# A change to a kernel

A Trainium2 kernel in raw Bass. Each change is traced through the code before it is run; then its result is given, and at the end why.

## The inputs

From the reference program:

~~~python
kernel_name = 'mk_gps_d2_gnn_r16_2d9c27'
~~~

The reference program's inputs, by name, type and shape:

~~~text
x: float32 [625, 1024]
src: int32 [20625]
dst: int32 [20625]
edge_type_8: int32 [20625]
L0_gnn_weight: float32 [8, 1024, 1024]
L0_gnn_root: float32 [1024, 1024]
L0_gnn_bias: float32 [1024]
L0_gnn_w_gate: float32 [2048, 1024]
L0_gnn_b_gate: float32 [1024]
L0_mix_W_qkv: float32 [3072, 1024]
L0_mix_b_qkv: float32 [3072]
L0_mix_W_proj: float32 [1024, 1024]
L0_mix_b_proj: float32 [1024]
L0_mix_proj_mat: float32 [64, 64]
L0_ffn_ln_g: float32 [1024]
L0_ffn_ln_b: float32 [1024]
L0_ffn_w1: float32 [256, 1024]
L0_ffn_w2: float32 [1024, 256]
L1_gnn_W: float32 [1024, 1024]
L1_gnn_b: float32 [1024]
L1_mix_Wq: float32 [1024, 1024]
L1_mix_bq: float32 [1024]
L1_mix_Wk: float32 [1024, 1024]
L1_mix_bk: float32 [1024]
L1_mix_Wv: float32 [1024, 1024]
L1_mix_bv: float32 [1024]
L1_mix_Wo: float32 [1024, 1024]
L1_mix_bo: float32 [1024]
L1_mix_P: float32 [64, 64]
L1_ffn_Wg_s: float32 [128, 1024]
L1_ffn_Wu_s: float32 [128, 1024]
L1_ffn_Wd_s: float32 [1024, 128]
L1_ffn_Wg: float32 [8, 128, 1024]
L1_ffn_Wu: float32 [8, 128, 1024]
L1_ffn_Wd: float32 [8, 1024, 128]
L1_ffn_Wr: float32 [8, 1024]
L1_ffn_rb: float32 [8]
~~~

## The kernel

This version passes the check below. Parts that the changes do not touch are left out, as marked.

~~~python
import itertools
import numpy as np
import concourse.bass as bass
from concourse import mybir
from concourse.alu_op_type import AluOpType as ALU
F32 = mybir.dt.float32
F32R = mybir.dt.float32r
F16 = mybir.dt.float16
BF16 = mybir.dt.bfloat16
I32 = mybir.dt.int32
I16 = mybir.dt.int16
U16 = mybir.dt.uint16
ACT = mybir.ActivationFunctionType
AX = mybir.AxisListType
NODES, D = 625, 1024
P, T = 125, 5
KT = D // 128
# ... lines 18 to 24 left out
NEXP = 8
HID = 128
FFN0 = 256
NP2 = 626
C1, C2 = 500, 125
# ... lines 30 to 41 left out
def build(nc, a, out):
    PE, DVE, ALE, POOL, SP = nc.tensor, nc.vector, nc.scalar, nc.gpsimd, nc.sync
    sems = {}
    def S(name):
        if name not in sems:
            sems[name] = nc.alloc_semaphore(name)
        return sems[name]
# ... lines 49 to 54 left out
    def at(name, shape, dt, offset):
        return nc.alloc_sbuf_tensor_at(name, shape, dt, offset=offset)
    R_STREAM = region(NST * 2048 + 2 * NSL * 2048)
    R_XT = region(2 * KT * NP2 * 4)
    R_A = region(50176)
    R_XN = region(2 * T * D * 2)
    R_NAT = region(T * D * 4)
    R_RING = region(T * 2048)
    R_EXTRA = region(20480)
# ... lines 64 to 73 left out
    nat = at("nat", [P, T, D], F32, R_NAT)
    ring = at("ring", [P, T, 512], F32, R_RING)
    ps = nc.alloc_psum_tensor("ps", [128, 8, 512], F32)
# ... lines 77 to 83 left out
    ident = const("ident", [128, 128], F32)
    ident16 = const("ident16", [128, 128], BF16)
# ... lines 86 to 102 left out
    mv = small("mv", [P, T, 2], F32)
    va = small("va", [P, T], F32)
    rs = small("rs", [P, T], F32)
    t5 = small("t5", [P, T], F32)
    dis = small("dis", [P, T], F32)
    r_first, r_first1, m_first = (small(n, [P, T], F32) for n in ("r_first", "r_first1", "m_first"))
# ... lines 109 to 116 left out
    qs = small("qs", [128, 1], F32)
# ... lines 118 to 129 left out
    def sig(ins, name):
        ins.then_inc(S(name), 1)
        return (name, nxt(name))
    def dma(dst, src, name, eng=None):
        (eng or ALE).dma_start(dst, src).then_inc(S(name), 16)
# ... lines 135 to 138 left out
    def wait(eng, *marks):
        for name, v in marks:
            eng.wait_ge(S(name), v)
# ... lines 142 to 163 left out
    def load_x(eng, m):
        eng.dma_start(nat[:, m, :], a["x"][m * P:(m + 1) * P, :]).then_inc(S(f"ld_x{m}"), 16)
# ... lines 166 to 173 left out
    for nm, dst in (("src", ed_src), ("dst", ed_dst), ("typ", ed_typ)):
        SP.dma_start(dst[:], a[nm].rearrange("(p c) -> p c", c=EC)).then_inc(S("ld_edges"), 16)
# ... lines 176 to 202 left out
    def split_chunk(c, q, turn):
        POOL.wait_ge(S(f"landed{q % NST}"), 16 * turn)
# ... lines 205 to 224 left out
    for g in range(G_PRE0):
        for m in range(T):
            POOL.wait_ge(S("bank_free"), (g + 1) * T + m + 1)
# ... lines 228 to 246 left out
    def split_act(c):
        ALE.wait_ge(S(f"landed{c % NST}"), 16 * (c // NST + 1))
        ALE.wait_ge(S("w_used"), c + 1)
        ALE.activation(w_hi[:, c % NSL, :], w_stage[:, c % NST, :], ACT.Copy).then_inc(S("hi_done"), 1)
# ... lines 251 to 254 left out
    PE.sem_inc(S("w_used"), NSL)
# ... lines 256 to 265 left out
    DVE.sem_inc(S("bank_free"), T)
# ... lines 267 to 282 left out
    def newton_after(mark):
        wait(DVE, mark)
        newton_rsqrt()
    def three(dst, l_hi, l_lo, r_hi, r_lo, first, last):
        PE.matmul(dst, l_hi, r_hi, start=first, stop=False)
        PE.matmul(dst, l_hi, r_lo, start=False, stop=False)
        return PE.matmul(dst, l_lo, r_hi, start=False, stop=last)
    def dense_pe(g, c0, g0, extra_wait=None, between=None, freed=(1, 2, 3, 4, 5)):
        for k in range(KT):
# ... lines 292 to 294 left out
            for m in range(T):
                if k == 0:
                    PE.wait_ge(S("bank_free"), (g + g0) * T + freed[m])
# ... lines 298 to 305 left out
    def dense_pe_rows(g, c0, g0):
        for m in range(T):
            PE.wait_ge(S("bank_free"), (g + g0) * T + m + 1)
# ... lines 309 to 319 left out
    def dense_turned(g, c0, g0, turned_before, between):
        for s in range(KT):
            b = s // 2
            PE.wait_ge(S("split_done"), NST + c0 + g * KT + s + 1)
            if s % 2 == 0:
                PE.wait_ge(S("bank_free"), (g + g0) * T + (5 if turned_before else 4) if b == 1 else
# ... lines 326 to 341 left out
    def dense_part(c0, g0, rows, behind):
        for k in range(KT):
            PE.wait_ge(S("split_done"), NST + c0 + k + 1)
            for m in rows:
                if k == 0:
                    PE.wait_ge(S("bank_free"), g0 * T + m + 1)
                last = three(ps[0:P, m, :], xt_hi[:, k, m * P:(m + 1) * P], xt_lo[:, k, m * P:(m + 1) * P],
                             w_hi[:, k, :], w_lo[:, k, :], k == 0, k == KT - 1)
                if m == T - 1:
                    last.then_inc(S("w_used"), 1)
                elif k == KT - 1:
                    last.then_inc(S("bank_full"), 1)
            behind(k)
# ... lines 355 to 359 left out
    def dense_to_pre(groups, bias0, side):
        c0, g0 = done["chunks"], done["groups"]
        tag = f"pre{g0}"
        bias_p = at("bias_" + tag, [P, 512], F32, R_EXTRA)
        def load_bias(g):
            ALE.wait_ge(S("bank_free"), (g + g0) * T + T)
            r = bias0 + L0_ORDER[g]
            ALE.dma_start(bias_p[:], a["bias"][r:r + 1, :].to_broadcast([P, 512])).then_inc(S("b" + tag), 16)
# ... lines 368 to 370 left out
        def evacuate(g):
            DVE.wait_ge(S("b" + tag), 16 * g + 16)
            for m in range(T):
# ... lines 374 to 376 left out
                DVE.tensor_tensor(ring[:, m, :], ps[0:P, m, :], bias_p[:], ALU.add).then_inc(S("bank_free"), 1)
        def evacuate_half(g, b, h):
            if (b, h) == (0, 0):
                ALE.wait_ge(S("bank_free"), (g + 1) * T)
# ... lines 381 to 383 left out
            elif h == 0 or b == 3:
# ... lines 385 to 387 left out
            hn = min(hn, NODES - h0)
            t_ = ALE.activation(ring_t[:, b, h0:h0 + hn], ps[:, 2 * (b % 2) + h, 0:hn], ACT.Identity,
                                bias=bias_t[:, L0_ORDER[g] - 4, b:b + 1])
            if h == 1 or b == 3:
                t_.then_inc(S("bank_free"), 1)
# ... lines 393 to 409 left out
    def first_stats(m):
        DVE.wait_ge(S(f"ld_x{m}"), 16)
        stats_tile(nat, m)
        DVE.drain()
        DVE.bn_aggr(mv[:, m, :], stats[:, m, :, :])
        DVE.drain()
        DVE.tensor_scalar(va[:, m:m + 1], mv[:, m, 1:2], 1e-5, None, ALU.add)
        DVE.drain().then_inc(S("x_var"), 1)
    def newton_row(m):
# ... lines 419 to 427 stand in the diff
        DVE.tensor_tensor(r, r, t, ALU.mult)
        DVE.drain()
    def first_norm(m):
        DVE.wait_ge(S("x_dev"), m + 1)
        newton_row(m)
        ln_tile(nat, nat, m).then_inc(S("x_norm"), 1)
    def first_low(m):
# ... lines 435 to 438 left out
        t_.then_inc(S("x_low"), 1)
    def first_dev(m):
        ALE.wait_ge(S("x_var"), m + 1)
        ALE.activation(t5[:, m:m + 1], va[:, m:m + 1], ACT.Sqrt).then_inc(S("x_dev"), 1)
    def first_high(m):
        ALE.wait_ge(S("x_turn"), m + 1)
        for j in range(2):
            t_ = ALE.activation(xt_hi[:, 4 * j:4 * j + 4, m * P:(m + 1) * P], first_view(m, j), ACT.Copy)
        t_.then_inc(S("x_hi"), 1)
    def first_turn(m):
        PE.wait_ge(S("x_norm"), m + 1)
        if m >= 2:
            PE.wait_ge(S("x_low"), m - 1)
        for k in range(KT):
            t_ = PE.transpose(ps[:, first_banks(m)[k // 4], (k % 4) * P:(k % 4 + 1) * P], nat[:, m, k * 128:(k + 1) * 128],
                              ident[0:P, 0:P])
# ... lines 455 to 470 left out
    DVE.tensor_copy(r_first[:], rs[:])
    DVE.tensor_scalar(r_first1[:], rs[:], 1.0, None, ALU.add)
    DVE.scalar_tensor_tensor(m_first[:], mv[:, :, 0], -1.0, rs[:], ALU.mult, ALU.mult)
# ... lines 474 to 492 left out
    PE.wait_ge(S("x_low"), 2)
    for rows in ((0, 1), (2, 3, 4)):
        if rows[0]:
            PE.wait_ge(S("x_low"), T)
        for k in range(KT):
            PE.wait_ge(S("split_done"), NST + k + 1)
            for m in rows:
                if k == 0:
                    PE.wait_ge(S("bank_free"), m + 1)
# ... lines 502 to 511 left out
    def natural16():
        wait(DVE, mk_xn)
# ... lines 514 to 560 left out
    def bucket_counts(evacuate):
# ... lines 562 to 596 left out
        return sig(DVE.drain(), "dve_step")
    def bucket_sums(mk):
        wait(PE, mk)
        PE.matmul(ps[0:P, 6, 0:NBUCKET], ltri[0:P, 0:P], b_tot[:], start=True, stop=True)
        return sig(PE.matmul(ps[:, 7, 0:NBUCKET], ones[0:P, :], b_tot[:], start=True, stop=True), "pe_step")
    def group_buckets(mk):
        wait(DVE, mk)
# ... lines 604 to 621 left out
        return sig(DVE.drain(), "dve_step")
    def pack_buckets(mk):
        wait(PE, mk)
# ... lines 625 to 652 left out
    def packed_buckets(mk):
        wait(DVE, mk)
# ... lines 655 to 662 left out
        return sig(DVE.drain(), "dve_step")
# ... lines 664 to 673 left out
    def scatter_act(c, j):
# ... lines 675 to 677 left out
        ALE.activation(sc_col[j][:], sc_lo[j][:], ACT.Copy, scale=e_col1[:, bass.ds(c, 1)]).then_inc(S("sc_scaled"), 1)
# ... lines 679 to 693 left out
    def hist_copy(g, gm):
# ... lines 695 to 697 left out
        ALE.activation(counts[gm][:, C1:NB], b1, ACT.Copy).then_inc(S("hi_rest"), 1)
        ALE.activation(counts[gm][:, 0:C1], b4, ACT.Copy).then_inc(S("hi_main"), 1)
# ... lines 700 to 722 left out
    def beside(dense, evacuate, evacuate_half, load_bias):
        mk = bucket_counts(evacuate)
        split_low_dve(16, 21)
        dense(1)
        mk = bucket_sums(mk)
        evacuate(1)
        split_low_dve(21, 24)
        mk = group_buckets(mk)
        dense(2)
        mk = pack_buckets(mk)
        positions(evacuate)
        mk = packed_buckets(mk)
# ... lines 735 to 743 left out
        wait(ALE, mk)
# ... lines 745 to 756 left out
        mk = sig(DVE.drain(), "dve_step")
        wait(PE, mk)
# ... lines 759 to 790 left out
        wait(DVE, mk_zero)
# ... lines 792 to 863 left out
    x1 = at("x1", [P, T, D], F32, R_A + T * D * 4)
# ... lines 865 to 869 left out
    w1q = at("w1q", [128, KT, FFN0], BF16, R_RING)
    w2q = at("w2q", [128, FFN0 // 128, D], BF16, R_RING + 4096)
# ... lines 872 to 887 left out
    for g in range(2):
        SP.dma_start(nat[:, :, g * 512:(g + 1) * 512], pre[g].rearrange("t p f -> p t f")).then_inc(S(f"ld_u{g}"), 16)
# ... lines 890 to 892 left out
    def sp_late(c):
# ... lines 894 to 897 left out
        if C_PROJ - 3 <= c < C_PROJ + 2:
            m = c - (C_PROJ - 3)
            SP.dma_start(x1[:, m, :], a["x"][m * P:(m + 1) * P, :]).then_inc(S("ld_res"), 16)
# ... lines 901 to 908 left out
        if c == C_GATE + 4:
            SP.wait_ge(S("wq_done"), 2)
            SP.dma_start(lng[:], a["ln_g"].to_broadcast([P, D])).then_inc(S("ld_ln"), 16)
            SP.dma_start(lnb[:], a["ln_b"].to_broadcast([P, D])).then_inc(S("ld_ln"), 16)
# ... lines 913 to 932 left out
    c0, g0 = done["chunks"], done["groups"]
    many = PE.value_load(flag_i[0:1, 0:1], min_val=0, max_val=1)
    def feed_pe(src, k, n):
        if n >= 2:
            PE.wait_ge(S("feed_lo"), n - 1)
        for m in range(T):
            dst = ps[:, 5 + n % 2, m * P:(m + 1) * P] if m < 4 else ps[:, 7, 128 * (n % 2):128 * (n % 2) + P]
# ... lines 940 to 943 left out
    def feed_act(k, n):
        ALE.wait_ge(S("feed_full"), n + 1)
        ALE.activation(xt_hi[:, k, 0:C1], ps[:, 5 + n % 2, 0:C1], ACT.Copy)
        ALE.activation(xt_hi[:, k, C1:NODES], ps[:, 7, 128 * (n % 2):128 * (n % 2) + P], ACT.Copy).then_inc(S("feed_hi"), 1)
    def feed_dve(k, n):
        DVE.wait_ge(S("feed_hi"), n + 1)
        DVE.tensor_tensor(xt_lo[:, k, 0:C1], ps[:, 5 + n % 2, 0:C1], xt_hi[:, k, 0:C1].bitcast(F32), ALU.subtract)
        DVE.tensor_tensor(xt_lo[:, k, C1:NODES], ps[:, 7, 128 * (n % 2):128 * (n % 2) + P],
                          xt_hi[:, k, C1:NODES].bitcast(F32), ALU.subtract).then_inc(S("feed_lo"), 1)
# ... lines 953 to 968 left out
    def att_pe_b(r):
        PE.wait_ge(S("a0_ld"), r * 48 + 48)
        PE.wait_ge(S("ag_free"), r * 18 + 21)
        for i in range(2):
            for m in range(T):
                dst = ps[0:P, 5 + i, m * 128:(m + 1) * 128] if m < 4 else ps[0:P, 7, i * 128:(i + 1) * 128]
                t_ = PE.matmul(dst, qt[:, i, m * P:(m + 1) * P], bd[:], start=True, stop=True)
        t_.then_inc(S("a0_B"), 1)
    def att_pe_c(r):
        PE.wait_ge(S("a0_E"), r + 1)
        for m in range(T):
            dst = ps[:, 5, m * P:(m + 1) * P] if m < 4 else ps[:, 6, 0:P]
# ... lines 981 to 994 left out
    def relation_pe(r, more):
        PE.wait_ge(S("a0_Dd"), r + 1)
        for i in range(2, 18):
# ... lines 998 to 1000 left out
            dst = ps[:, bank, 0:hn]
# ... lines 1002 to 1033 left out
    PE.wait_ge(S("bank_free"), G_PRE0 * T + T)
# ... lines 1035 to 1038 left out
    def relation_act(r):
        for i in range(2, 18):
# ... lines 1041 to 1043 left out
            ALE.activation(xt_hi[:, j // 2, h0:h0 + hn], mtmp[j % 4][:, 0:hn], ACT.Copy).then_inc(S("mt_hi"), 1)
        ALE.wait_ge(S("a0_Bd"), r + 1)
        fview = qkf[:].rearrange("p i t f -> p (i t) f")
        ALE.activation(fview, fview, ACT.Exp, scale=att_scale, bias=eps_t[:]).then_inc(S("a0_E"), 1)
        ALE.wait_ge(S("a0_C"), r + 1)
        ALE.activation(qft[:, 0:C1], ps[:, 5, 0:C1], ACT.Copy).then_inc(S("a0_Ca"), 1)
    xn32 = at("xn32", [P, T, D], F32, R_XN)
    def norm_again(m):
        ALE.activation(xn32[:, m, :], x1[:, m, :], ACT.Identity, scale=r_first[:, m:m + 1], bias=m_first[:, m:m + 1])
        ALE.activation(x1[:, m, :], x1[:, m, :], ACT.Identity, scale=r_first1[:, m:m + 1],
                       bias=m_first[:, m:m + 1]).then_inc(S("x_again"), 1)
# ... lines 1055 to 1071 left out
    def counts_dve(r):
# ... lines 1073 to 1077 left out
        DVE.reciprocal(rcnt[:, 0:NODES], rcnt[:, 0:NODES]).then_inc(S("rcnt"), 1)
# ... lines 1079 to 1098 left out
    def att_dve_back(r, heads):
        DVE.wait_ge(S("a0_D"), r + 1)
        parts = ((7, 0, 3), (5, 3, 2))
        for bk, m0, n in parts:
            v_ = ps[0:P, bk, 0:130 * n].rearrange("p (t f) -> p t f", f=130)
# ... lines 1104 to 1107 left out
        for bk, m0, n in parts:
            v_ = ps[0:P, bk, 0:130 * n].rearrange("p (t f) -> p t f", f=130)
# ... lines 1110 to 1113 left out
    def relation_dve(r, more):
# ... lines 1115 to 1141 left out
        for gg in range(2):
# ... lines 1143 to 1151 left out
            for m in range(T):
                wait_bank(DVE, r * 2 + gg, m, c0, g0)
                u_ = nat[:, m, gg * 512:(gg + 1) * 512]
                DVE.wait_ge(S("bank_free"), (r * 2 + g0) * T + T)
                DVE.tensor_tensor(u_, u_, ps[0:P, m, :], ALU.add).then_inc(S("bank_free"), 1)
# ... lines 1157 to 1167 left out
    c0, g0 = done["chunks"], done["groups"]
    c1, g1 = c0 + 2 * KT, g0 + 2
# ... lines 1170 to 1183 left out
    for rows in ((0, 1), (2, 3, 4)):
        dense_part(c1, g1, rows, lambda k: None)
    dense_pe_rows(1, c1, g1)
    MAGIC = 1.5 * 2.0 ** 23
# ... lines 1188 to 1191 left out
    for i, w in enumerate((w1, w2)):
        wf = w[:].rearrange("p k f -> p (k f)")
        ALE.activation(wf, wf, ACT.Copy, scale=rgam[:, i:i + 1], bias=MAGIC).then_inc(S("w_round"), 1)
    for i, (w, wq) in enumerate(((w1, w1q), (w2, w2q))):
        ALE.wait_ge(S("w_clip"), i + 1)
        ALE.activation(wq[:].rearrange("p k f -> p (k f)"), w[:].rearrange("p k f -> p (k f)"), ACT.Copy,
                       bias=-MAGIC).then_inc(S("wq_done"), 1)
    for k in range(KT):
        kc = slice(k * 128, (k + 1) * 128)
        feed_act(k, KT + k)
        ALE.activation(nat[:, :, kc], nat[:, :, kc], ACT.Tanh).then_inc(S("tanh"), 1)
# ... lines 1203 to 1219 left out
    def proj_evac(g, m):
        wait_bank(DVE, g, m, c0, g0)
        o = x1[:, m, g * 512:(g + 1) * 512]
        DVE.tensor_tensor(o, o, ps[0:P, m, :], ALU.add).then_inc(S("bank_free"), 1)
# ... lines 1224 to 1230 left out
    DVE.tensor_scalar(gam[:], ps[:, 7, 504:506], 1.0 / (FFN0 * D), 1e-5, ALU.mult, ALU.add)
# ... lines 1232 to 1234 left out
    for i, w in enumerate((w1, w2)):
        DVE.wait_ge(S("w_round"), i + 1)
        wf = w[:].rearrange("p k f -> p (k f)")
        DVE.tensor_scalar(wf, wf, MAGIC - 1.0, MAGIC + 1.0, ALU.max, ALU.min).then_inc(S("w_clip"), 1)
# ... lines 1239 to 1248 left out
    def gate_front(g):
        c = slice(g * 512, g * 512 + 512)
        DVE.tensor_tensor(z[:, :, c], z[:, :, c], nat[:, :, c], ALU.mult)
        DVE.drain()
        DVE.tensor_tensor(x1[:, :, c], x1[:, :, c], z[:, :, c], ALU.add)
        DVE.drain()
    def gate_evac(g, m):
        c = slice(g * 512, g * 512 + 512)
        wait_bank(DVE, g, m, c1, g1)
        DVE.tensor_tensor(z[:, m, c], nat[:, m, c], ps[0:P, m, :], ALU.mult).then_inc(S("bank_free"), 1)
        DVE.wait_ge(S("bank_free"), (g + g1 + 1) * T + m + 1)
        DVE.tensor_tensor(x1[:, m, c], x1[:, m, c], z[:, m, c], ALU.add)
        DVE.drain()
        stats_tile(x1, m, (g,))
    N_SEG, SEG = 8, 128
    habs = at("habs", [P, T, D], F32, R_XN)
    glabs = at("glabs", [P, T, FFN0], F32, R_XN + 10240)
    cand = {w: at(f"cand{w}", [P, T * w // SEG * 8], F32, R_EXTRA + 16384) for w in (D, FFN0)}
    def candidates(source, name, width, m):
        for j in range(2):
            DVE.wait_ge(S(name), 2 * m + j + 1)
            n = width // SEG // 2
            for i in range(j * n, (j + 1) * n):
                o = (m * 2 * n + i) * 8
                DVE.max(cand[width][:, o:o + 8], source[:, m, i * SEG:(i + 1) * SEG])
    def absolute(source, target, name, width, m):
        for j in range(2):
            c = slice(j * width // 2, (j + 1) * width // 2)
            ALE.activation(target[:, m, c], source[:, m, c], ACT.Abs).then_inc(S(name), 1)
    def norm_var(m):
        DVE.drain()
        DVE.bn_aggr(mv[:, m, :], stats[:, m, :, :])
        DVE.drain()
        DVE.tensor_scalar(va[:, m:m + 1], mv[:, m, 1:2], 1.0 + 1e-5, 1e-10, ALU.mult, ALU.add)
        DVE.drain().then_inc(S("h_var"), 1)
    def norm_rows(m):
        r, t, v_ = rs[:, m:m + 1], t5[:, m:m + 1], va[:, m:m + 1]
# ... lines 1286 to 1294 stand in the diff
        DVE.tensor_tensor(r, r, t, ALU.mult)
        DVE.scalar_tensor_tensor(nat[:, m, :], x1[:, m, :], mv[:, m, 0:1], lng[:], ALU.subtract, ALU.mult)
        DVE.drain()
        DVE.scalar_tensor_tensor(nat[:, m, :], nat[:, m, :], r, lnb[:], ALU.mult, ALU.add).then_inc(S("h_norm"), 1)
    DVE.wait_ge(S("ld_z"), 32)
    gate_front(0)
    gate_front(1)
# ... lines 1302 to 1304 left out
    for m in range(T):
        gate_evac(1, m)
        norm_var(m)
        if m >= 1:
            candidates(habs, "h_abs", D, m - 1)
# ... lines 1310 to 1312 left out
        ALE.wait_ge(S("h_norm"), m + 1)
        absolute(nat, habs, "h_abs", D, m)
    candidates(habs, "h_abs", D, T - 1)
# ... lines 1316 to 1323 left out
    q_ok15 = small("q_ok15", [128, 15], F32)
    q_steps = small("q_steps", [128, 3], F32)
    q_halves = small("q_halves", [128, 3], F32)
    q_full = small("q_full", [P, 1], F32)
    q_many = small("q_many", [128, 1], I32)
    q_over = small("q_over", [P, 1], F32)
# ... lines 1330 to 1336 stand in the diff
        first = RANKED.index(width) * (ROUNDS + 1)
        masks = RANKED.index(width) * (7 * ROUNDS + 1)
        ck_hi = at(tag + "_hi", [P, nc_], I16, R_EXTRA + 17664)
        ck_lo = at(tag + "_lo", [P, nc_], U16, R_EXTRA + 18304)
# ... lines 1341 to 1346 stand in the diff
                    t_ = PE.matmul(ps[0:80, 0, j:j + 1], hot[:, j, 80 * b:80 * b + 80], ones_b[0:P, :], start=(b == 0),
                                   stop=(b == nc_ // 80 - 1))
            t_.then_inc(S("rk_part"), 1)
            PE.wait_ge(S("rk_copied"), first + i + 1)
            PE.matmul(ps[:, 1, 0:columns], ones[0:80, :], q_part7[:, 0:columns], start=True, stop=True).then_inc(S("rk_count"), 1)
        def sum_dve(i, columns):
            if beside:
                beside()
            DVE.wait_ge(S("rk_part"), first + i + 1)
            DVE.tensor_copy(q_part7[:, 0:columns], ps[0:80, 0, 0:columns]).then_inc(S("rk_copied"), 1)
            if beside:
                beside()
        DVE.drain()
        DVE.memset(q_rank[:], float(rank))
# ... lines 1361 to 1389 left out
        mk = sig(DVE.drain(), "dve_step")
        wait(PE, mk)
        mk = sig(PE.matmul(ps[:, 2, 0:1], ones[0:P, :], q_full[:], start=True, stop=True), "pe_step")
# ... lines 1393 to 1395 left out
        for r in range(4):
# ... lines 1397 to 1404 left out
            m15 = sig(DVE.drain(), "dve_step")
            wait(PE, m15)
            m15 = sig(PE.matmul(ps[:, 3, 0:15], ones[0:P, :], q_cnt15[:], start=True, stop=True), "pe_step")
            wait(DVE, m15)
# ... lines 1409 to 1411 left out
        wait(DVE, mk)
        DVE.tensor_scalar(q_many[:], ps[:, 2, 0:1], 0.5, None, ALU.is_gt)
        mk = sig(DVE.drain(), "dve_step")
        wait(PE, mk)
# ... lines 1416 to 1423 left out
    def search_all(h, width, rank):
# ... lines 1425 to 1443 left out
        def count_dve(name, i, keys, beside=None):
# ... lines 1445 to 1450 left out
            if beside:
                beside()
# ... lines 1453 to 1472 left out
        def search_dve():
            DVE.memset(q_rank[:], float(rank))
# ... lines 1475 to 1496 left out
                search_dve()
    def quant_scale(i):
        DVE.tensor_scalar(qs[:], qcur[:].bitcast(F32), 1e-5, None, ALU.max)
        DVE.drain()
        DVE.tensor_scalar(qrs[:], qs[:], gam[:, i:i + 1], 1.0 / 127.0, ALU.mult, ALU.mult)
        DVE.reciprocal(qs[:], qs[:])
# ... lines 1503 to 1586 stand in the diff
        for h in range(2):
            DVE.wait_ge(S("down_full"), 2 * m + h + 1)
            o = x1[:, m, h * 512:(h + 1) * 512]
            DVE.scalar_tensor_tensor(o, ps[0:P, down_bank(m) + h, :], qrs[0:P, :], o, ALU.mult,
                                     ALU.add).then_inc(S("down_free"), 1)
    def down_var(m):
# ... lines 1593 to 1598 stand in the diff
            return (6, 7) if o == AGAIN else (5, 6)
        return (4, 5) if o == AGAIN else (7, m)
    def tile_view(m, j, o):
        return ps[:, tile_banks(m, o)[j], 0:4 * P].rearrange("p (k n) -> p k n", k=4)
    def tile_var(m, o):
        DVE.drain()
        DVE.bn_aggr(mv[:, m, :], stats[:, m, :, :])
        DVE.drain()
        DVE.tensor_scalar(va[:, m:m + 1], mv[:, m, 1:2], 1e-5, None, ALU.add)
        DVE.drain().then_inc(S("x_var"), 1)
# ... lines 1609 to 1616 stand in the diff
    def tile_high(m, o):
        ALE.wait_ge(S("x_turn"), o + m + 1)
        for j in range(2):
            t_ = ALE.activation(xt_hi[:, 4 * j:4 * j + 4, m * P:(m + 1) * P], tile_view(m, j, o), ACT.Copy)
        t_.then_inc(S("x_hi"), 1)
    def tile_low(m, o):
        DVE.wait_ge(S("x_hi"), o + m + 1)
        for j in range(2):
            t_ = DVE.tensor_tensor(xt_lo[:, 4 * j:4 * j + 4, m * P:(m + 1) * P], tile_view(m, j, o),
                                   xt_hi[:, 4 * j:4 * j + 4, m * P:(m + 1) * P].bitcast(F32), ALU.subtract)
        t_.then_inc(S("x_low"), 1)
    def tile_turn(m, o):
# ... lines 1629 to 1651 stand in the diff
    c_nat = at("c_nat", [P, T, NODES], F32, R_NAT)
    h_nat = [at(f"h_nat{h}", [P, T, 512], F32, R_XN + h * 10240) for h in range(2)]
    hp_lo = [at(f"hp_lo{h}", [P, T, 512], F32R, R_XN + h * 10240) for h in range(2)]
    hp_hi = [at(f"hp_hi{h}", [P, T, 512], F32R, R_NAT + h * 10240) for h in range(2)]
    ao1 = at("ao1", [P, T, D], F32, R_A)
    bias_l1 = at("bias_l1", [P, 512], F32, R_EXTRA)
    bias_o = at("bias_o", [P, 2, 512], F32, R_NAT + 12544)
    qt_even = at("a1_qt0", [128, 2, NP2], F32, R_XN)
    qt_odd = at("a1_qt1", [128, 2, NP2], F32, R_XN + 5120)
    kf_early = at("a1_kf0", [P, T, 128], F32, R_XN + 10240)
    qf_early = at("a1_qf0", [128, NP2], F32, R_XN + 12800)
    vx_even = at("a1_vx0", [P, T, 130], F32, R_XN + 15328)
# ... lines 1664 to 1679 left out
    c0, g0 = done["chunks"], done["groups"]
# ... lines 1681 to 1693 left out
    def load_qk(h):
# ... lines 1695 to 1701 left out
        for i in range(2):
            SP.dma_start(qt_of(h)[:, i, 0:NODES], pre_t[2 * i + h // HALF, h % HALF]).then_inc(S(f"a1_qk{h % 2}"), 16)
# ... lines 1704 to 1726 left out
        load_chunk(c, c % NSL)
    for m in range(T):
        ALE.sem_inc(S(f"stl1_{m}"), 16)
    def load_bias1(g):
        ALE.wait_ge(S("bank_free"), (g + g0) * T + T)
        r = B_PRE1 + L1_ORDER[g]
        ALE.dma_start(bias_l1[:], a["bias"][r:r + 1, :].to_broadcast([P, 512])).then_inc(S("ld_bl1"), 16)
# ... lines 1734 to 1764 stand in the diff
    ALE.dma_start(bd[64:128, 64:128], a["pm1"]).then_inc(S("ld_bd1"), 16)
    def att1_pe(s):
        if s in B_STEP:
            h = B_STEP.index(s)
            qt = qt_of(h)
            PE.wait_ge(S(f"a1_qk{h % 2}"), h // 2 * 32 + 32)
            if h == HALF:
# ... lines 1772 to 1778 left out
            for m in range(T):
                dst = ps[0:P, 5, m * 128:(m + 1) * 128] if m < 4 else ps[0:P, 7, 384:512]
                PE.matmul(dst, qt[:, 1, m * P:(m + 1) * P], bd[:], start=True, stop=True)
# ... lines 1782 to 1798 left out
    def ct_pe(k):
        PE.wait_ge(S("ct_done"), k + 1)
        for t in range(T):
            dst = ps[0:P, 5, t * P:(t + 1) * P] if t < 4 else ps[0:P, 6, 0:P]
            t_ = PE.transpose(dst, c_nat[:, t, k * P:(k + 1) * P], ident[0:P, 0:P])
# ... lines 1804 to 1813 left out
    def agg1_pe(n):
        h, m = n // T, n % T
        if m == 0:
            PE.wait_ge(S("hp_ready"), h + 1)
        PE.wait_ge(S("bank_free"), (h + G_AGG) * T + m + 1)
        for k in range(T):
            c = slice(m * P, (m + 1) * P)
            t_ = three(ps[0:P, m, :], ct_hi[:, k, c], ct_lo[k][:, c], hp_hi[h][:, k, :], hp_lo[h][:, k, :], k == 0, k == T - 1)
        t_.then_inc(S("bank_full" if m < T - 1 else "agg1_last"), 1)
    def beside_proj1(k, m):
# ... lines 1824 to 1843 stand in the diff
        else:
            dense_pe(g, c0, g0, between=beside_pre1(g), freed=(3, 3, 4, 5, 5) if g - 1 in TURNED1 else (1, 2, 3, 4, 5))
    for n in range(2 * T):
        agg1_pe(n)
        att1_pe(S_AGG + n)
        if n >= 6:
# ... lines 1850 to 1853 left out
    def beside_last(k):
        if k in (3, 5):
            tile_turn(k // 4, LAST)
    dense_part(C_P1 + KT, G_P1 + 1, (0, 1), lambda k: None)
    dense_part(C_P1 + KT, G_P1 + 1, (2, 3, 4), beside_last)
    def store1(g):
        for m in range(T):
            ALE.wait_ge(S("bank_free"), (g + g0 + 1) * T + m + 1)
            ALE.dma_start(pre[L1_ORDER[g], m], ring[:, m, :]).then_inc(S(f"stl1_{m}"), 16)
    def store_turned(g, b):
        for m in pieces_of(b):
            c = PIECES[m][1]
            ALE.wait_ge(S("bank_free"), (g + g0 + 1) * T + m + 1)
            ALE.dma_start(pre_t[L1_ORDER[g] - 2, b][:, c], ring_t[:, b, c]).then_inc(S(f"stl1_{m}"), 16)
    def hp_act(h):
        if h == 1:
            ALE.wait_ge(S("a1_C"), HEADS2 - 1)
        for m in range(T):
            ALE.wait_ge(S("bank_free"), (6 + h + g0 + 1) * T + m + 1)
            ALE.activation(hp_hi[h][:, m, :], h_nat[h][:, m, :], ACT.Copy, scale=dis[:, m:m + 1]).then_inc(S("hp_hi"), 1)
# ... lines 1874 to 1887 left out
    def evac_pre1(g):
# ... lines 1889 to 1892 left out
        for m in range(T):
# ... lines 1894 to 1899 left out
            DVE.tensor_tensor(o, ps[0:P, m, :], bias_l1[:], ALU.add).then_inc(S("bank_free"), 1)
    def evac_turned(g, b):
# ... lines 1902 to 1907 left out
        bias = bias_t[:, L1_ORDER[g] - 2, b:b + 1]
        for m in pieces_of(b):
# ... lines 1910 to 1914 left out
            t_.then_inc(S("bank_free"), 1)
    def hp_dve(h, m):
        DVE.wait_ge(S("hp_hi"), h * T + m + 1)
        t_ = DVE.scalar_tensor_tensor(hp_lo[h][:, m, :], h_nat[h][:, m, :], dis[:, m:m + 1], hp_hi[h][:, m, :].bitcast(F32),
                                      ALU.mult, ALU.subtract)
        if m == T - 1:
            t_.then_inc(S("hp_ready"), 1)
    def att1_dve(s):
# ... lines 1923 to 1939 left out
        if s in D_STEP:
# ... lines 1941 to 1943 left out
            for bk, m0, n in parts:
                v_ = ps[0:P, bk, 0:130 * n].rearrange("p (t f) -> p t f", f=130)
# ... lines 1946 to 1949 left out
            for bk, m0, n in parts:
                v_ = ps[0:P, bk, 0:130 * n].rearrange("p (t f) -> p t f", f=130)
# ... lines 1952 to 1955 left out
    def agg1_dve(n):
# ... lines 1957 to 1962 left out
        DVE.scalar_tensor_tensor(o, ps[0:P, m, :], dis[:, m:m + 1], o, ALU.mult, ALU.add).then_inc(S("bank_free"), 1)
# ... lines 1964 to 2014 left out
    def proj1_evac(g, m):
        wait_bank(DVE, g, m, C_P1, G_P1)
        o = x1[:, m, g * 512:(g + 1) * 512]
        DVE.tensor_tensor(o, o, ps[0:P, m, :], ALU.add).then_inc(S("bank_free"), 1)
# ... lines 2019 to 2037 left out
    mk = dma(wr[:], a["wrt"], "ld_wr")
    mk = dma(rb[:], a["rb"].to_broadcast([P, NEXP]), "ld_wr")
    for m in range(T):
        proj1_evac(0, m)
    wait(DVE, mk)
# ... lines 2043 to 2047 left out
        h0, hn, bank = H_ROUTER[i]
# ... lines 2049 to 2053 left out
        h0, hn, bank = H_ROUTER[i]
# ... lines 2055 to 2088 left out
    c0, g0 = done["chunks"], done["groups"]
    def beside_up(rows):
        def behind(k):
# ... lines 2092 to 2095 left out
            if rows[0] == 2 and k == 3:
                PE.wait_ge(S("x_low"), LAST + T)
# ... lines 2098 to 2104 left out
    for rows in ((0, 1), (2, 3), (4,)):
        PE.wait_ge(S("x_low"), LAST + rows[-1] + 1)
# ... lines 2107 to 2111 left out
    def turn_cw():
        PE.wait_ge(S("cw_nat"), 1)
        PE.wait_ge(S("bank_free"), (g0 + 1) * T + T)
        for t in range(T):
            dst = ps[0:NEXP, 4, t * P:(t + 1) * P] if t < 4 else ps[0:NEXP, 6, 384:384 + P]
            t_ = PE.transpose(dst, cw[:, t, :], ident[0:P, 0:P])
        t_.then_inc(S("cw_turn"), 1)
    def turn_hid(e):
# ... lines 2120 to 2122 left out
        for t in range(T):
            dst = ps[:, 5 + 2 * e, t * P:(t + 1) * P] if t < 4 else ps[:, 6, 256 * e:256 * e + P]
# ... lines 2125 to 2136 left out
    for c in range(4):
        PE.wait_ge(S("split_done"), NST + c0 + G_UP * KT + c + 1)
        for kk in range(2):
            k = 2 * c + kk
            for b in range(2):
                if k == 0:
                    PE.wait_ge(S("bank_free"), (G_UP + g0) * T + (3 if b == 0 else 5))
# ... lines 2144 to 2154 left out
    mk = sig(DVE.drain(), "dve_step")
    wait(ALE, mk)
    mk = sig(ALE.activation(pr[:], pr[:], ACT.Sigmoid), "act_step")
    wait(DVE, mk)
# ... lines 2159 to 2173 left out
    mk_cw = sig(DVE.drain(), "cw_nat")
    for m in range(T):
# ... lines 2176 to 2178 left out
        if m >= 4:
            ALE.wait_ge(S("bank_free"), (g0 + 1) * T + m - 3)
        ALE.activation(s_[:], blocks[:, :, 0, :], ACT.Silu).then_inc(S("sil_done"), 1)
        DVE.wait_ge(S("sil_done"), m + 1)
        DVE.tensor_tensor(hid[:, m, :].rearrange("p (e h) -> p e h", e=2), s_[:], blocks[:, :, 1, :],
                          ALU.mult).then_inc(S("bank_free"), 1)
    def silu_turned(e):
        g, j = e // 2, e % 2
        ALE.wait_ge(S("w_used"), NSL + c0 + g * KT + (4 * j + 2 if e < NEXP else 4))
        ALE.wait_ge(S("bank_free"), (g + g0 + 1) * T + 2 * j)
# ... lines 2189 to 2191 left out
        t_.then_inc(S("bank_free"), 1)
    def times_up(e):
        g, j = e // 2, e % 2
        DVE.wait_ge(S("w_used"), NSL + c0 + g * KT + (4 * j + 4 if e < NEXP else 4))
        DVE.wait_ge(S("bank_free"), (g + g0 + 1) * T + 2 * j + 1)
        for h, (h0, hn) in enumerate(EVEN):
            hn = min(hn, NODES - h0)
            t_ = DVE.tensor_tensor(hid_t[:, e, h0:h0 + hn], sil_t[:, h0:h0 + hn], ps[:, 2 + h, 0:hn], ALU.mult)
            if h == 1 or j == 1 or e == NEXP:
                t_.then_inc(S("bank_free"), 1)
        if e == NEXP:
            DVE.wait_ge(S("bank_free"), (g + g0 + 1) * T + 3)
            DVE.sem_inc(S("bank_free"), 2)
    def weigh(e):
# ... lines 2206 to 2213 left out
        ALE.activation(ht_hi(e), hid_t[:, e, 0:NODES], ACT.Copy).then_inc(S("ht_high"), 1)
        DVE.wait_ge(S("ht_high"), e + 1)
        DVE.tensor_tensor(ht_lo[:, e, 0:NODES], hid_t[:, e, 0:NODES], ht_hi(e).bitcast(F32), ALU.subtract).then_inc(S("ht_low"), 1)
# ... lines 2217 to 2219 left out
    DVE.tensor_copy(lgt[:, C1:NODES], ps[0:NEXP, 6, 384:384 + P]).then_inc(S("cw_copied"), 1)
    ALE.wait_ge(S("cw_copied"), 1)
    ALE.dma_start(cw_dram.rearrange("a (e n) -> (a e) n", e=NEXP), lgt[:, 0:NODES]).then_inc(S("cw_moved"), 16)
    ALE.wait_ge(S("cw_moved"), 16)
    for i in range(4):
        ALE.dma_start(cw_b[:, 2 * i:2 * i + 2, :].rearrange("p e n -> p (e n)"),
                      cw_dram[:, 2 * i * NODES:(2 * i + 2) * NODES].to_broadcast([128, 2 * NODES])).then_inc(S(f"cw_pair{i}"), 16)
    for e in range(2):
        ALE.wait_ge(S("hid_turn"), e + 1)
        ALE.activation(hid_t[:, e, 0:C1], ps[:, 5 + 2 * e, 0:C1], ACT.Copy)
        ALE.activation(hid_t[:, e, C1:NODES], ps[:, 6, 256 * e:256 * e + P], ACT.Copy).then_inc(S("hid_copied"), 1)
# ... lines 2231 to 2244 left out
    c0, g0 = done["chunks"], done["groups"]
    y = out.rearrange("(t p) d -> t p d", p=P)
    def down_part(h, experts, rows):
        for m in rows:
            for e in experts:
# ... lines 2250 to 2254 left out
                if e == 0:
                    PE.wait_ge(S("bank_free"), (h + g0) * T + (m + 1 if h else (1, 1, 2, 3, 3)[m]))
# ... lines 2257 to 2267 left out
    for h in range(2):
        for m in range(T):
# ... lines 2270 to 2281 left out
            if h == 0:
                DVE.wait_ge(S("y_done"), n_part[0])
                DVE.sem_inc(S("bank_free"), 1)
    for eng in (ALE, SP):
        eng.wait_ge(S("st_out"), 16 * n_part[0])
def kernel(**inputs):
# ... lines 2288 to 2305 left out
    bias = np.concatenate([v[n] for n in ("L0_gnn_bias", "L0_gnn_b_gate", "L0_mix_b_qkv", "L0_mix_b_proj", "L1_gnn_b",
# ... lines 2307 to 2323 left out
~~~

## The check

Each version is built for the chip and then run in the instruction-level simulator with its race detector on. The run must end, and the outputs must be finite and agree with the reference within bounds. A version can fail by a data race, a semaphore race, a deadlock, NaN or inf, wrong values, a read of memory that it has not written, or a refusal by the build. The simulator fills memory that was never written with NaN and refuses most reads of bytes that still belong to an earlier tile. The race detector takes semaphore waits and drains, with what follows from them, as order. Queue order serves between TensorE's matmuls and transposes, except in the row-tile case below; on another engine it does not order a compute instruction's write after an earlier compute instruction's read, whatever the distance. It also counts as data races, when nothing orders them, two engines on one PSUM bank and 32-partition quadrant, reads included; two matmuls from different row tiles of one tiling mode into one bank and quadrant; and two Pool instructions in which different Q7 cores both read or both write the same 16 partitions, the cores being counted from each operand's start partition. A wait on an engine's compute instruction covers its earlier compute instructions. Most reads of SBUF or PSUM bytes last written under another tensor's name are refused, padding included.

## Change 1, to the kernel above

~~~diff
--- before.py
+++ after.py
@@ -419,9 +419,7 @@
         r, t, v_ = rs[:, m:m + 1], t5[:, m:m + 1], va[:, m:m + 1]
         DVE.reciprocal(r, t)
         DVE.drain()
-        DVE.tensor_tensor(t, r, r, ALU.mult)
-        DVE.drain()
-        DVE.tensor_tensor(t, t, v_, ALU.mult)
+        DVE.scalar_tensor_tensor(t, r, v_, r, ALU.mult, ALU.mult)
         DVE.drain()
         DVE.tensor_scalar(t, t, -0.5, 1.5, ALU.mult, ALU.add)
         DVE.drain()
@@ -1286,9 +1284,7 @@
         DVE.wait_ge(S("h_dev"), m + 1)
         DVE.reciprocal(r, t)
         DVE.drain()
-        DVE.tensor_tensor(t, r, r, ALU.mult)
-        DVE.drain()
-        DVE.tensor_tensor(t, t, v_, ALU.mult)
+        DVE.scalar_tensor_tensor(t, r, v_, r, ALU.mult, ALU.mult)
         DVE.drain()
         DVE.tensor_scalar(t, t, -0.5, 1.5, ALU.mult, ALU.add)
         DVE.drain()
@@ -1330,7 +1326,7 @@
     q_part7 = small("q_part7", [80, 7], F32)
     ROUNDS = 5
     RANKED = (D, FFN0)
-    def find_rank(h, width, rank, beside=None):
+    def find_rank(h, width, rank, turn, beside=None):
         n = T * width
         nc_ = n // SEG * 8
         tag = f"r{width}"
@@ -1341,6 +1337,7 @@
         hot = at(tag + "_hot", [P, 7, nc_], BF16, R_EXTRA + 8192)
         parts = lambda dt: cand[width][:].bitcast(dt).rearrange("p (n two) -> p n two", two=2)
         def pick_pe(i, columns):
+            turn(i)
             for j in range(columns):
                 PE.wait_ge(S("rk_mask"), masks + 7 * i + j + 1)
                 for b in range(nc_ // 80):
@@ -1503,84 +1500,74 @@
         DVE.drain()
         DVE.tensor_scalar(qs[:], qs[:], 127.0, None, ALU.mult)
         DVE.drain()
-    ps16 = ps[:].bitcast(BF16)
-    def quant_product(h, hq, width, hqt, product):
-        nk = width // 128
-        back = {}
-        def front(m):
-            DVE.tensor_scalar(h[:, m, :], h[:, m, :], qs[0:P, :], 127.0, ALU.mult, ALU.min)
-            DVE.drain()
-            DVE.tensor_scalar(h[:, m, :], h[:, m, :], -128.0, MAGIC, ALU.max, ALU.add)
-            wait(ALE, sig(DVE.drain(), "dve_step"))
-            wait(PE, sig(ALE.activation(hq[:, m, :], h[:, m, :], ACT.Copy, bias=-MAGIC), "act_step"))
-            if m >= 2:
-                wait(PE, back[m - 2])
-            for k in range(nk):
-                t_ = PE.transpose(ps16[:, 6 + m % 2, k * 128:k * 128 + P], hq[:, m, k * 128:(k + 1) * 128], ident16[0:P, 0:P])
-            return sig(t_, "pe_step")
-        def rest(m, mk):
-            wait(DVE, mk)
-            back[m] = sig(DVE.tensor_copy(hqt[:, :, m * P:(m + 1) * P],
-                                          ps16[:, 6 + m % 2, 0:nk * 128].rearrange("p (k n) -> p k n", k=nk)[:, :, 0:P]), "dve_step")
-            wait(PE, back[m])
-            product(m)
-        marks = [front(0)]
-        for m in range(T):
-            if m + 1 < T:
-                marks.append(front(m + 1))
-            rest(m, marks[m])
-    hq = at("hq", [P, T, D], BF16, R_EXTRA)
-    hqt = at("hqt", [128, KT, NODES], BF16, R_XN)
+    h_t = at("h_t", [128, KT, NODES], F32, R_A)
+    hq_t = at("hq_t", [128, KT, NODES], BF16, R_XN)
     gl = at("gl", [P, T, FFN0], F32, R_NAT)
-    glq = at("glq", [P, T, FFN0], BF16, R_EXTRA)
-    glt = at("glt", [128, FFN0 // 128, NODES], BF16, R_XN)
+    gl_t = at("gl_t", [128, 2, NODES], F32, R_A)
+    gq_t = at("gq_t", [128, 2, NODES], BF16, R_XN)
     early = iter(range(C_L1, C_L1 + NSL))
     def split_next():
         for c in itertools.islice(early, 1):
             split_dve(c)
-    find_rank(nat, D, 3201, split_next)
+    def turn_h(m):
+        if m < T:
+            PE.wait_ge(S("h_norm"), m + 1)
+            if m >= 2:
+                PE.wait_ge(S("h_copied"), m - 1)
+            for k in range(KT):
+                t_ = PE.transpose(ps[:, 4 + 2 * (m % 2) + k // 4, (k % 4) * P:(k % 4 + 1) * P], nat[:, m, k * 128:(k + 1) * 128],
+                                  ident[0:P, 0:P])
+            t_.then_inc(S("h_turn"), 1)
+            ALE.wait_ge(S("h_turn"), m + 1)
+            for j in range(2):
+                t_ = ALE.activation(h_t[:, 4 * j:4 * j + 4, m * P:(m + 1) * P],
+                                    ps[:, 4 + 2 * (m % 2) + j, 0:4 * P].rearrange("p (k n) -> p k n", k=4), ACT.Copy)
+            t_.then_inc(S("h_copied"), 1)
+    def turn_gl(j):
+        if j < 2:
+            PE.wait_ge(S("gl_done"), T)
+            for m in range(T):
+                dst = ps[:, 4 + 2 * j, m * P:(m + 1) * P] if m < 4 else ps[:, 5 + 2 * j, 0:P]
+                t_ = PE.transpose(dst, gl[:, m, j * 128:(j + 1) * 128], ident[0:P, 0:P])
+            t_.then_inc(S("h_turn"), 1)
+            ALE.wait_ge(S("h_turn"), T + j + 1)
+            ALE.activation(gl_t[:, j, 0:C1], ps[:, 4 + 2 * j, 0:C1], ACT.Copy)
+            ALE.activation(gl_t[:, j, C1:NODES], ps[:, 5 + 2 * j, 0:P], ACT.Copy).then_inc(S("h_copied"), 1)
+    def round_part(v_, o, n):
+        DVE.tensor_scalar(v_, v_, qs[:], 127.0, ALU.mult, ALU.min)
+        DVE.drain()
+        DVE.tensor_scalar(v_, v_, -128.0, MAGIC, ALU.max, ALU.add).then_inc(S("h_round"), 1)
+        ALE.wait_ge(S("h_round"), n)
+        ALE.activation(o, v_, ACT.Copy, bias=-MAGIC).then_inc(S("h_int"), 1)
+    find_rank(nat, D, 3201, turn_h, split_next)
     quant_scale(0)
-    def up0(m):
-        for k in range(KT):
-            t_ = PE.matmul(ps[0:P, m, 0:FFN0], hqt[:, k, m * P:(m + 1) * P], w1q[:, k, :], start=(k == 0), stop=(k == KT - 1))
-        up_marks.append(sig(t_, "pe_step"))
-    up_marks = []
-    quant_product(nat, hq, D, hqt, up0)
+    DVE.wait_ge(S("h_copied"), T)
+    for k in range(KT):
+        round_part(h_t[:, k, :], hq_t[:, k, :], k + 1)
+        PE.wait_ge(S("h_int"), k + 1)
+        for m in range(T):
+            t_ = PE.matmul(ps[0:P, m, 0:FFN0], hq_t[:, k, m * P:(m + 1) * P], w1q[:, k, :], start=(k == 0), stop=(k == KT - 1))
+            if k == KT - 1:
+                t_.then_inc(S("up_done"), 1)
     for m in range(T):
-        wait(ALE, up_marks[m])
+        ALE.wait_ge(S("up_done"), m + 1)
         ALE.activation(gl[:, m, :], ps[0:P, m, 0:FFN0], ACT.Gelu, scale=qrs[0:P, :]).then_inc(S("gl_done"), 1)
         ALE.wait_ge(S("gl_done"), m + 1)
         absolute(gl, glabs, "gl_abs", FFN0, m)
         candidates(glabs, "gl_abs", FFN0, m)
-    find_rank(gl, FFN0, 801)
+    find_rank(gl, FFN0, 801, turn_gl)
     quant_scale(1)
+    DVE.wait_ge(S("h_copied"), T + 2)
     down_free = {}
-    def round_gl(m):
-        DVE.tensor_scalar(gl[:, m, :], gl[:, m, :], qs[0:P, :], 127.0, ALU.mult, ALU.min)
-        DVE.drain()
-        DVE.tensor_scalar(gl[:, m, :], gl[:, m, :], -128.0, MAGIC, ALU.max, ALU.add).then_inc(S("gl_round"), 1)
-        ALE.wait_ge(S("gl_round"), m + 1)
-        ALE.activation(glq[:, m, :], gl[:, m, :], ACT.Copy, bias=-MAGIC).then_inc(S("gl_done"), 1)
-    def turn_gl(m):
-        PE.wait_ge(S("gl_done"), T + m + 1)
-        if m >= 2:
-            PE.wait_ge(S("gl_copied"), m - 1)
-        for k in range(FFN0 // 128):
-            t_ = PE.transpose(ps16[:, 6 + m % 2, k * 128:k * 128 + P], glq[:, m, k * 128:(k + 1) * 128], ident16[0:P, 0:P])
-        t_.then_inc(S("gl_turn"), 1)
-        ALE.wait_ge(S("gl_turn"), m + 1)
-        ALE.activation(glt[:, :, m * P:(m + 1) * P],
-                       ps16[:, 6 + m % 2, 0:FFN0].rearrange("p (k n) -> p k n", k=FFN0 // 128)[:, :, 0:P],
-                       ACT.Copy).then_inc(S("gl_copied"), 1)
     def down_bank(m):
         return 2 * (m % 2) if m < T - 1 else 2
     def down_pe(m):
-        PE.wait_ge(S("gl_copied"), m + 1)
+        PE.wait_ge(S("h_int"), KT + m + 1)
         for h in range(2):
             if m >= 2:
                 PE.wait_ge(S("down_free"), 2 * (m - 2 if m < T - 1 else m - 1) + h + 1)
             for k in range(FFN0 // 128):
-                t_ = PE.matmul(ps[0:P, down_bank(m) + h, :], glt[:, k, m * P:(m + 1) * P], w2q[:, k, h * 512:(h + 1) * 512],
+                t_ = PE.matmul(ps[0:P, down_bank(m) + h, :], gq_t[:, k, m * P:(m + 1) * P], w2q[:, k, h * 512:(h + 1) * 512],
                                start=(k == 0), stop=(k == FFN0 // 128 - 1))
             t_.then_inc(S("down_full"), 1)
     def down_add(m):
@@ -1593,6 +1580,12 @@
         DVE.drain()
         stats_tile(x1, m)
         tile_var(m, AGAIN)
+    def norm_scale(m):
+        newton_row(m)
+        DVE.scalar_tensor_tensor(m_first[:, m:m + 1], mv[:, m, 0:1], -1.0, rs[:, m:m + 1], ALU.mult, ALU.mult)
+        return DVE.drain()
+    def norm_act(m):
+        return ALE.activation(nat[:, m, :], x1[:, m, :], ACT.Identity, scale=rs[:, m:m + 1], bias=m_first[:, m:m + 1])
     AGAIN, LAST = T, 2 * T
     def tile_banks(m, o):
         if m % 2 == 0:
@@ -1609,8 +1602,6 @@
         ALE.wait_ge(S("x_var"), o + m + 1)
         ALE.activation(t5[:, m:m + 1], va[:, m:m + 1], ACT.Sqrt).then_inc(S("x_dev"), 1)
     def tile_norm(m, o):
-        if (m, o) == (0, AGAIN):
-            DVE.wait_ge(S("gl_done"), 2 * T)
         DVE.wait_ge(S("x_dev"), o + m + 1)
         newton_row(m)
         ln_tile(x1, nat, m).then_inc(S("x_norm"), 1)
@@ -1629,23 +1620,15 @@
         PE.wait_ge(S("x_norm"), o + m + 1)
         if m >= 2:
             PE.wait_ge(S("x_low"), o + m - 1)
-        elif o == AGAIN:
-            PE.wait_ge(S("gl_copied"), T)
         for k in range(KT):
             t_ = PE.transpose(ps[:, tile_banks(m, o)[k // 4], (k % 4) * P:(k % 4 + 1) * P], nat[:, m, k * 128:(k + 1) * 128],
                               ident[0:P, 0:P])
         t_.then_inc(S("x_turn"), 1)
     for m in range(T):
-        round_gl(m)
-    turn_gl(0)
-    turn_gl(1)
-    down_pe(0)
-    turn_gl(2)
-    down_pe(1)
-    turn_gl(3)
-    turn_gl(4)
-    down_pe(2)
-    down_pe(3)
+        c = slice(m * P, (m + 1) * P)
+        round_part(gl_t[:, :, c], gq_t[:, :, c], KT + m + 1)
+    for m in range(4):
+        down_pe(m)
     ct_hi = at("ct_hi", [P, T, NP2], F32R, R_EXTRA + 2048)
     ct_lo = [at(f"ct_lo{k}", [P, NP2], F32R, R_A + 2 * T * D * 4 + k * 2560 if k < 3 else R_EXTRA + 2048 + 12544 + (k - 3) * 2528)
              for k in range(T)]
@@ -1734,31 +1717,25 @@
     load_bias1(0)
     ALE.dma_start(bias_t[:].rearrange("p g b -> p (g b)"), a["bias"][B_PRE1 + 2:B_PRE1 + 6, :].rearrange(
         "g (b f) -> f (g b)", f=128), allow_slow_non_contiguous=True).then_inc(S("ld_bt"), 16)
+    def again_scale(m):
+        DVE.wait_ge(S("x_dev"), AGAIN + m + 1)
+        norm_scale(m).then_inc(S("h_scale"), 1)
+    def again_norm(m):
+        ALE.wait_ge(S("h_scale"), m + 1)
+        norm_act(m).then_inc(S("x_norm"), 1)
     down_add(0)
     down_var(0)
-    down_add(1)
-    down_var(1)
-    tile_norm(0, AGAIN)
-    tile_norm(1, AGAIN)
-    tile_high(0, AGAIN)
-    tile_high(1, AGAIN)
-    down_add(2)
-    tile_low(0, AGAIN)
-    tile_low(1, AGAIN)
-    down_var(2)
-    tile_norm(2, AGAIN)
-    tile_high(2, AGAIN)
-    down_add(3)
-    down_var(3)
-    tile_low(2, AGAIN)
-    tile_norm(3, AGAIN)
-    tile_high(3, AGAIN)
-    down_add(4)
-    down_var(4)
-    tile_low(3, AGAIN)
-    tile_norm(4, AGAIN)
-    tile_high(4, AGAIN)
-    tile_low(4, AGAIN)
+    for m in range(T):
+        if m + 1 < T:
+            down_add(m + 1)
+        again_scale(m)
+        again_norm(m)
+        if m >= 1:
+            tile_low(m - 1, AGAIN)
+        tile_high(m, AGAIN)
+        if m + 1 < T:
+            down_var(m + 1)
+    tile_low(T - 1, AGAIN)
     ALE.dma_start(bias_o[:], a["bias"][B_PROJ1:B_PROJ1 + 2, :].rearrange("(o g) f -> o g f", o=1).to_broadcast(
         [P, 2, 512])).then_inc(S("ld_bo"), 16)
     ALE.dma_start(bd[0:64, 0:64], a["pm1"]).then_inc(S("ld_bd1"), 16)
@@ -1824,20 +1801,17 @@
         if m == T - 1 and k < 4:
             feed_pe(ao1, 4 + k, FEED1 + 4 + k)
     tile_turn(0, AGAIN)
-    tile_turn(1, AGAIN)
-    def beside_again(rows):
+    def beside_again(m):
         def behind(k):
-            if rows[0] == 0 and k in (1, 5):
-                tile_turn(2 + k // 5, AGAIN)
-            if rows[0] == 0 and k == 2:
+            if k == 1 and m + 1 < T:
+                tile_turn(m + 1, AGAIN)
+            if m == 0 and k == 3:
                 down_pe(4)
-            if rows[0] == 2 and k == 1:
-                tile_turn(4, AGAIN)
         return behind
-    for rows in ((0, 1), (2, 3), (4,)):
-        PE.wait_ge(S("x_low"), AGAIN + rows[-1] + 1)
-        PE.wait_ge(S("down_free"), 6 if rows[0] == 0 else 2 * T)
-        dense_part(c0, g0, rows, beside_again(rows))
+    for m in range(T):
+        PE.wait_ge(S("x_low"), AGAIN + m + 1)
+        PE.wait_ge(S("down_free"), 6 if m < 2 else 2 * T)
+        dense_part(c0, g0, (m,), beside_again(m))
     for g in range(1, G_PRE1):
         if g in TURNED1:
             dense_turned(g, c0, g0, g - 1 in TURNED1, beside_pre1(g))
~~~

### Trace

1. The hunks in order.
- `newton_row`: two multiplies on `t` become one `scalar_tensor_tensor(t, r, v_, r, mult, mult)`.
- `norm_rows`: the same change.
- `find_rank` gains a parameter `turn`.
- `pick_pe` calls `turn(i)` before its `rk_mask` waits.
- `quant_product`, `hq`, `glq` and `ps16` go. `h_t`/`gl_t` at `R_A` and `hq_t`/`gq_t` at `R_XN` come, with `turn_h`, `turn_gl` (banks 4 to 7, `h_turn`, `h_copied`) and `round_part` (`h_round`, `h_int`).
- `norm_scale` and `norm_act` are new. `tile_norm` loses a `gl_done` wait and `tile_turn` a `gl_copied` wait.
- The driver loops for down, again and dense rows are rewritten, with `h_scale` new.

2. Newton step. `t = (r*v_)*r` equals the old r*r*v_ up to rounding. `r` is [P,1] and `v_` serves as a [P,1] pointer scalar, all fp32 in SBUF. A `DVE.drain()` stands before and after, so the overwrite of `t` follows the reciprocal's read of it. This closes.

3. `turn(i)` trip counts. `first = RANKED.index(width) * (ROUNDS + 1)` gives six calls, i = 0..5, with ROUNDS = 5. `turn_h` acts for 0..4 and `turn_gl` for 0..1. The calls themselves are left out, but the six increments of `rk_part` per width agree with this. `h_turn` ends at T + 2 and `h_copied` at 7, matching `DVE.wait_ge(S("h_copied"), T + 2)`.

4. `turn_h(0)` on PE: `PE.wait_ge(S("h_norm"), 1)`, then eight transposes into `ps[:, 4 + 0 + k // 4, ...]`, so banks 4 and 5, columns 0:500, all 128 partitions. `if m >= 2` adds no wait at m = 0. Question: who else uses bank 4 at that time?

5. The gate product uses it. `dense_pe_rows(1, c1, g1)` fills banks 0..4 row by row, and `gate_evac(1, m)` reads `ps[0:P, m, :]`. At m = 4 that is bank 4, partitions 0..124, columns 0..511. PE's own write of bank 4 precedes its transposes in queue order. The DVE read must therefore be ordered before the transposes by some wait on PE.

6. What `h_norm >= 1` covers. The increment is on the last instruction of `norm_rows(0)` on DVE. The call line is in the omitted 1310 to 1312, but its place is bounded. At m = 1 the printed loop issues `candidates(habs, "h_abs", D, 0)`, which makes DVE wait for `h_abs`. ALE raises `h_abs` only after `ALE.wait_ge(S("h_norm"), 1)`. So `norm_rows(0)` must stand on DVE before `candidates(..., 0)`, or DVE would wait for itself. `gate_evac(1, 4)` is issued three trips later. `h_norm >= 1` therefore covers `gate_evac(1, 0)` and not `gate_evac(1, 4)`.

7. Does another wait hold PE back? Previously the first PE action in `pick_pe` was `PE.wait_ge(S("rk_mask"), masks + 7 * i + j + 1)`, and rk_mask follows all candidates on DVE. That wait now comes after `turn(i)`. The bank_free waits in `dense_pe_rows(1, ...)`, at most (1 + g1) * T + 5, count releases of the previous group, not of this one. ALE is different: its queue holds `ALE.wait_ge(S("h_norm"), 5)` from the abs loop before any `turn_h` copy, so writes of `h_t` at `R_A` come after every norm row. PE has no such earlier wait in the printed lines. The omitted lines 1316 to 1323 and 1361 to 1389 could hold one, but nothing printed shows it.

8. Result on bank 4. With DVE still normalising rows 1 to 3, PE finishes dense row 4, sees `h_norm` at 1 and transposes tile 0 into bank 4. `gate_evac(1, 4)` then reads that bank with nothing ordering the two. The Trainium skill's PSUM page says that two engines on one bank and quadrant at the same time collide, reads included, and the hardware does not stall. Even without overlap in time, the transposes overwrite an unread product.

9. Banks 6 and 7 for m = 1: `h_norm >= 2` is on DVE, after its `gam` read of `ps[:, 7, 504:506]`, and the feeds of banks 5 to 7 were consumed before the gate dense could run. Those banks hold. At m = 2, bank 4 again, `h_copied >= 1` orders the ACT read of tile 0.

10. `round_part` up: `hq_t` is 8 * 625 * 2 = 10000 bytes over `habs`. ACT writes it after `h_round`, which follows the candidate reads on DVE. `h_t` at 20000 bytes stays below `x1` at `R_A + 20480`. The up matmuls into banks 0..4 wait on `h_int`, hence on DVE's search reads and on `h_copied`. All operands are legal.

11. `gl`/`gl_t`: ACT writes `gl` over `nat` after `up_done`, which covers PE's transposes of `nat`. `gl_t` follows ACT's earlier reads of `h_t` through h_int, PE and `up_done`. `gq_t` over `hq_t` follows the up matmuls. `h_round` and `h_int` run 9..13 for the five row blocks, agreeing with `PE.wait_ge(S("h_int"), KT + m + 1)`.

12. Removed waits. `gl_done >= 2T` protected reads of `gl`; now `norm_act` overwrites `nat` after `h_scale`, on DVE behind `down_add(0)`, and so behind PE's transposes of `gl`. `gl_copied` protected banks 6 and 7; `x_norm` is now raised by ACT after its `gl_t` copies.

13. Cycle check. `down_pe(4)` at row 0, k = 3 waits for `down_free` from `down_add(3)`, which needs `down_pe(3)`, issued earlier. DVE's `down_add(4)`, in trip 3, comes after `tile_low(1)`, whose turn is issued at row 0, k = 1. Row 0 needs `tile_low(0)` and `down_free` 6, both in DVE trip 1. No cycle appears.

14. Weighing: the one open fault is bank 4 between `turn_h(0)` on PE and `gate_evac(1, 4)` on DVE. It is independent of timing for an order-based detector and precedes any wrong number it would cause. Only an unseen PE wait in the omitted search lines would remove it. The forecast is a data race.

Verdict before the run: it fails with a data race (chance of passing: 24 in 100).

### Result

The version failed with a data race.

~~~text
PsumBankConflict: PSUM bank conflict (core 0): DVE READ(ps) and the earlier PE WRITE(ps) both use PSUM bank 4, partitions 0-31, and nothing orders them: the earlier instruction is PE instruction #6412 and engine DVE is only synchronized with PE instructions through #6408.
Prior Instruction I-12785 :  PE Matmult out=[dt.float32@ps_set+2423:[[4096, 128], [1, 125]]] in=[dt.float32@ident_58_set:[[128, 125], [1, 125]], dt.float32@nat_56_set+384:[[5120, 125], [1, 128]]] start_tensor_calc=True stop_tensor_calc=True is_transpose=True tile_size=(128, 128) tile_position=(0, 0) 
Current Instruction I-12677 : DVE TensorTensor wait:S[w_used]>=248 out=[dt.float32@z_325_set+4608:[[5120, 125], [1, 512]]] in=[dt.float32@nat_56_set+4608:[[5120, 125], [1, 512]], dt.float32@ps_set+2048:[[4096, 125], [1, 512]]] op=AluOpType.mult  update:S[bank_free]++1
~~~

## Trying a fix

Step 8 found this. PE instruction #6412 is the k = 3 transpose of `turn_h(0)` into bank 4; I-12677 is the product of `gate_evac(1, 4)`. DVE knows PE only through #6408. A repair must make PE wait for that product's `bank_free` increment before the turns.

~~~diff
--- before.py
+++ after.py
@@ -1540,4 +1540,5 @@
         ALE.wait_ge(S("h_round"), n)
         ALE.activation(o, v_, ACT.Copy, bias=-MAGIC).then_inc(S("h_int"), 1)
+    PE.wait_ge(S("bank_free"), (g1 + 2) * T + T)
     find_rank(nat, D, 3201, turn_h, split_next)
     quant_scale(0)
~~~

`gate_evac(1, 4)` itself waits for `(1 + g1 + 1) * T + 5` after its increment, which is the new count. That increment needs only gate matmuls already issued on PE, so no cycle arises, and later `bank_free` increments follow later PE work. All gate reads then precede the turns. The risk is a second fault in the rewritten loops or in left-out loads over `R_XN`, `R_A` and `R_EXTRA`, which the first one hid. Chance of passing: 77 in 100.

The patched version passed the check.

The pass confirms that the added wait orders `gate_evac(1, 4)` before the turns without a deadlock; the patched version was not run on a chip. The patch cures the fault and gives up only the turn of tile 0 beside the gate products, since `turn_h(1)` already stood behind the `rk_mask` waits of `pick_pe(0)`. The try's "A repair must make PE wait" is too strict: turning tile 0 in banks that no gate product uses would also avoid this conflict. The forecast's "needs only gate matmuls already issued on PE" is false: DVE first passes `candidates`, which wait for `h_abs` from ALE. None of these waits needs a turn.

## Why change 1 failed

The rule, one engine at a time on a PSUM bank and quadrant, reads included, stands in the check text and on the Trainium skill's PSUM page. Before the change the first PE wait in `pick_pe` was on `rk_mask`, behind all gate products on DVE (inferred: the lines that raise `rk_mask` are left out).

A chip could be harmed too: by the PSUM page, colliding accesses raise an error and colliding reads mostly return wrong data. Even without overlap in time the transposes could replace the product before it is read (not run).

The trace in hindsight. Steps 4 to 8 decided it. Step 3's six calls per width and step 7's absence of another PE wait rested on left-out lines; the message settles the latter, since DVE and PE were unordered there. Step 6 bounded an unprinted call by a sound argument. Step 9's account of banks 5 to 7 is partly a guess about unprinted feeds; the patched version still uses those banks, though its added wait now stands before them. The checks in steps 2 and 10 to 13 touch lines the patched version keeps, so its pass bears them out in the simulator. No second fault was named, and none showed.

To carry over. When transposes are moved ahead of a wait that used to hold PE back, list which other engine last reads or writes each PSUM bank they write, and check that a remaining wait covers that access; here it is row 4's product in bank 4, which a wait for row 0 does not cover.
